# Tensor-engine synchronisation with the ScalarE preloads in the GRU recurrence loop

A Trainium2 kernel in raw Bass, reviewed for correctness before it was run.

## The reference

~~~python
import numpy as np
import jax
import jax.numpy as jnp
def _softmax(x, axis=-1):
    return jax.nn.softmax(x, axis=axis)
def _gelu(x):
    return jax.nn.gelu(x, approximate=True)
def _silu(x):
    return jax.nn.silu(x)
def _sigmoid(x):
    return jax.nn.sigmoid(x)
def _layernorm(x, axis=-1, eps=1e-05):
    m = jnp.mean(x, axis=axis, keepdims=True)
    v = jnp.var(x, axis=axis, keepdims=True)
    return (x - m) / jnp.sqrt(v + eps)
def _scatter_add(tgt, idx, src, axis=0):
    return tgt.at[idx].add(src)
def _segment_sum(src, seg, n):
    return jax.ops.segment_sum(src, seg, n)
kernel_name = 'mk_gnn_resnorm_d4_gnn_r8_b63580'
def setup_inputs(seed: int=0):
    np.random.seed(seed)
    _w = jnp.asarray
    def _rec_inputs():
        import jax
        import jax.numpy as jnp
        _gk = jax.random.key(seed)
        x = -8.776e-05 + 1 * jax.random.normal(jax.random.fold_in(_gk, 1), (1250, 512), jnp.float32)
        src = jax.random.randint(jax.random.fold_in(_gk, 2), (20000,), 0, 1250, jnp.int32)
        dst = jnp.minimum((1250 * jax.random.uniform(jax.random.fold_in(_gk, 3), (20000,)) ** 2.0).astype(jnp.int32), 9999)
        _o = jnp.argsort(dst, stable=True)
        src = src[_o]
        dst = dst[_o]
        edge_weight = jax.random.uniform(jax.random.fold_in(_gk, 13), (20000,), jnp.float32, 0.0, 0.999998)
        return (x, src, dst, edge_weight)
    x, src, dst, edge_weight = _rec_inputs()
    def _L0_gnn_setup():
        import jax, jax.numpy as jnp
        import numpy as np
        N, E = (1250, 80000)
        IN, HID, OUT = (512, 512, 512)
        def gcn_conv(x, edge_index, W, b, num_nodes):
            src, dst = (edge_index[0], edge_index[1])
            ones = jnp.ones((src.shape[0],), x.dtype)
            deg = jax.ops.segment_sum(ones, dst, num_segments=num_nodes) + 1.0
            inv = jax.lax.rsqrt(deg)
            h = x @ W
            norm = inv[src] * inv[dst]
            agg = jax.ops.segment_sum(h[src] * norm[:, None], dst, num_segments=num_nodes)
            agg = agg + h * (inv * inv)[:, None]
            return agg + b
        def gru(x_seq, W_ih, W_hh, b_ih, b_hh):
            H = W_hh.shape[1]
            pre_i = x_seq @ W_ih.T + b_ih
            def step(h, pi):
                ph = h @ W_hh.T + b_hh
                r = jax.nn.sigmoid(pi[:H] + ph[:H])
                z = jax.nn.sigmoid(pi[H:2 * H] + ph[H:2 * H])
                n = jnp.tanh(pi[2 * H:] + r * ph[2 * H:])
                h_new = (1.0 - z) * n + z * h
                return (h_new, h_new)
            h0 = jnp.zeros((H,), x_seq.dtype)
            _, ys = jax.lax.scan(step, h0, pre_i)
            return ys
        key = jax.random.key(seed)
        ks = jax.random.split(key, 8)
        x = jax.random.normal(ks[0], (N, IN), dtype=jnp.float32)
        edge_index = jax.random.randint(ks[1], (2, E), 0, N, dtype=jnp.int64)
        s = lambda fan: 1.0 / np.sqrt(fan)
        W1 = jax.random.normal(ks[2], (IN, HID), jnp.float32) * s(IN)
        b1 = jnp.zeros((HID,), jnp.float32)
        W2 = jax.random.normal(ks[3], (HID, OUT), jnp.float32) * s(HID)
        b2 = jnp.zeros((OUT,), jnp.float32)
        W_ih = jax.random.normal(ks[4], (3 * HID, OUT), jnp.float32) * s(HID)
        W_hh = jax.random.normal(ks[5], (3 * HID, HID), jnp.float32) * s(HID)
        b_ih = jnp.zeros((3 * HID,), jnp.float32)
        b_hh = jnp.zeros((3 * HID,), jnp.float32)
        W_fc = jax.random.normal(ks[6], (HID, OUT), jnp.float32) * s(HID)
        b_fc = jnp.zeros((OUT,), jnp.float32)
        return {'x': x, 'edge_index': edge_index, 'W1': W1, 'b1': b1, 'W2': W2, 'b2': b2, 'W_ih': W_ih, 'W_hh': W_hh, 'b_ih': b_ih, 'b_hh': b_hh, 'W_fc': W_fc, 'b_fc': b_fc}
    _L0_gnn_all = _L0_gnn_setup()
    _L0_gnn_in = {k: v for k, v in _L0_gnn_all.items() if k in ('W1', 'b1', 'W2', 'b2', 'W_ih', 'W_hh', 'b_ih', 'b_hh', 'W_fc', 'b_fc')}
    del _L0_gnn_all
    def _L1_gnn_setup():
        import jax, jax.numpy as jnp
        import numpy as np
        N = 1250
        E = 20000
        IN_C = 512
        HID = 512
        OUT_C = 512
        BN_EPS = 1e-05
        key = jax.random.key(seed)
        ks = jax.random.split(key, 8)
        x = jax.random.normal(ks[0], (N, IN_C), dtype=jnp.float32)
        src = jax.random.randint(ks[1], (E,), 0, N)
        off = jax.random.randint(ks[2], (E,), 1, N)
        dst = (src + off) % N
        edge_index = jnp.stack([src, dst]).astype(jnp.int64)
        W1 = jax.random.normal(ks[3], (IN_C, HID), dtype=jnp.float32) * (1.0 / np.sqrt(IN_C))
        b1 = jnp.zeros((HID,), dtype=jnp.float32)
        gamma = jnp.ones((HID,), dtype=jnp.float32)
        beta = jnp.zeros((HID,), dtype=jnp.float32)
        W2 = jax.random.normal(ks[4], (HID, OUT_C), dtype=jnp.float32) * (1.0 / np.sqrt(HID))
        b2 = jnp.zeros((OUT_C,), dtype=jnp.float32)
        return {'x': x, 'W1': W1, 'b1': b1, 'gamma': gamma, 'beta': beta, 'W2': W2, 'b2': b2, 'edge_index': edge_index}
    _L1_gnn_all = _L1_gnn_setup()
    _L1_gnn_in = {k: v for k, v in _L1_gnn_all.items() if k in ('W1', 'b1', 'gamma', 'beta', 'W2', 'b2')}
    del _L1_gnn_all
    def _L2_gnn_setup():
        import jax, jax.numpy as jnp
        import numpy as np
        N_NODES = 4096
        N_EDGES = 32768
        D = 512
        NUM_EXPERTS = 4
        TOP_K = 2
        LAYERS = 2
        key = jax.random.key(seed)
        ks = jax.random.split(key, 8)
        x = jax.random.normal(ks[0], (N_NODES, D), dtype=jnp.float32)
        edge_index = jax.random.randint(ks[1], (2, N_EDGES), 0, N_NODES, dtype=jnp.int64)
        s = 1.0 / np.sqrt(D)
        gate_W = jax.random.uniform(ks[2], (D, NUM_EXPERTS), jnp.float32, -s, s)
        gate_b = jax.random.uniform(ks[3], (NUM_EXPERTS,), jnp.float32, -s, s)
        Wl = jax.random.uniform(ks[4], (NUM_EXPERTS, LAYERS, D, D), jnp.float32, -s, s)
        bl = jax.random.uniform(ks[5], (NUM_EXPERTS, LAYERS, D), jnp.float32, -s, s)
        Wr = jax.random.uniform(ks[6], (NUM_EXPERTS, LAYERS, D, D), jnp.float32, -s, s)
        return {'x': x, 'gate_W': gate_W, 'gate_b': gate_b, 'Wl': Wl, 'bl': bl, 'Wr': Wr, 'edge_index': edge_index}
    _L2_gnn_all = _L2_gnn_setup()
    _L2_gnn_in = {k: v for k, v in _L2_gnn_all.items() if k in ('gate_W', 'gate_b', 'Wl', 'bl', 'Wr')}
    del _L2_gnn_all
    def _L3_gnn_setup():
        import jax, jax.numpy as jnp
        import numpy as np
        N_NODES = 6250
        N_EDGES = 100000
        M_IN = 512
        H_OUT = 512
        key = jax.random.key(seed)
        k1, k2, k3, k4, k5 = jax.random.split(key, 5)
        X = jax.random.normal(k1, (N_NODES, M_IN), dtype=jnp.float32)
        limit = float(np.sqrt(6.0 / (M_IN + H_OUT)))
        W = jax.random.uniform(k2, (M_IN, H_OUT), dtype=jnp.float32, minval=-limit, maxval=limit)
        edge_src = jax.random.randint(k3, (N_EDGES,), 0, N_NODES, dtype=jnp.int64 if jax.config.jax_enable_x64 else jnp.int32)
        edge_dst = jax.random.randint(k4, (N_EDGES,), 0, N_NODES, dtype=jnp.int64 if jax.config.jax_enable_x64 else jnp.int32)
        edge_vals = jax.random.uniform(k5, (N_EDGES,), dtype=jnp.float32, minval=0.0, maxval=1.0)
        return {'X': X, 'W': W, 'edge_src': edge_src, 'edge_dst': edge_dst, 'edge_vals': edge_vals}
    _L3_gnn_all = _L3_gnn_setup()
    _L3_gnn_in = {k: v for k, v in _L3_gnn_all.items() if k in ('W',)}
    del _L3_gnn_all
    return {'x': x, 'src': src, 'dst': dst, 'edge_weight': edge_weight, 'L0_gnn_W1': _L0_gnn_in['W1'], 'L0_gnn_b1': _L0_gnn_in['b1'], 'L0_gnn_W2': _L0_gnn_in['W2'], 'L0_gnn_b2': _L0_gnn_in['b2'], 'L0_gnn_W_ih': _L0_gnn_in['W_ih'], 'L0_gnn_W_hh': _L0_gnn_in['W_hh'], 'L0_gnn_b_ih': _L0_gnn_in['b_ih'], 'L0_gnn_b_hh': _L0_gnn_in['b_hh'], 'L0_gnn_W_fc': _L0_gnn_in['W_fc'], 'L0_gnn_b_fc': _L0_gnn_in['b_fc'], 'L1_gnn_W1': _L1_gnn_in['W1'], 'L1_gnn_b1': _L1_gnn_in['b1'], 'L1_gnn_gamma': _L1_gnn_in['gamma'], 'L1_gnn_beta': _L1_gnn_in['beta'], 'L1_gnn_W2': _L1_gnn_in['W2'], 'L1_gnn_b2': _L1_gnn_in['b2'], 'L2_gnn_gate_W': _L2_gnn_in['gate_W'], 'L2_gnn_gate_b': _L2_gnn_in['gate_b'], 'L2_gnn_Wl': _L2_gnn_in['Wl'], 'L2_gnn_bl': _L2_gnn_in['bl'], 'L2_gnn_Wr': _L2_gnn_in['Wr'], 'L3_gnn_W': _L3_gnn_in['W']}
def reference(x, src, dst, edge_weight, L0_gnn_W1, L0_gnn_b1, L0_gnn_W2, L0_gnn_b2, L0_gnn_W_ih, L0_gnn_W_hh, L0_gnn_b_ih, L0_gnn_b_hh, L0_gnn_W_fc, L0_gnn_b_fc, L1_gnn_W1, L1_gnn_b1, L1_gnn_gamma, L1_gnn_beta, L1_gnn_W2, L1_gnn_b2, L2_gnn_gate_W, L2_gnn_gate_b, L2_gnn_Wl, L2_gnn_bl, L2_gnn_Wr, L3_gnn_W):
    import jax
    import jax.numpy as jnp
    def _L0_gnn_ref(x, edge_index, W1, b1, W2, b2, W_ih, W_hh, b_ih, b_hh, W_fc, b_fc):
        import jax, jax.numpy as jnp
        import numpy as np
        N, E = (1250, 80000)
        IN, HID, OUT = (512, 512, 512)
        def gcn_conv(x, edge_index, W, b, num_nodes):
            src, dst = (edge_index[0], edge_index[1])
            ones = jnp.ones((src.shape[0],), x.dtype)
            deg = jax.ops.segment_sum(ones, dst, num_segments=num_nodes) + 1.0
            inv = jax.lax.rsqrt(deg)
            h = x @ W
            norm = inv[src] * inv[dst]
            agg = jax.ops.segment_sum(h[src] * norm[:, None], dst, num_segments=num_nodes)
            agg = agg + h * (inv * inv)[:, None]
            return agg + b
        def gru(x_seq, W_ih, W_hh, b_ih, b_hh):
            H = W_hh.shape[1]
            pre_i = x_seq @ W_ih.T + b_ih
            def step(h, pi):
                ph = h @ W_hh.T + b_hh
                r = jax.nn.sigmoid(pi[:H] + ph[:H])
                z = jax.nn.sigmoid(pi[H:2 * H] + ph[H:2 * H])
                n = jnp.tanh(pi[2 * H:] + r * ph[2 * H:])
                h_new = (1.0 - z) * n + z * h
                return (h_new, h_new)
            h0 = jnp.zeros((H,), x_seq.dtype)
            _, ys = jax.lax.scan(step, h0, pre_i)
            return ys
        h = jax.nn.relu(gcn_conv(x, edge_index, W1, b1, N))
        h = jax.nn.relu(gcn_conv(h, edge_index, W2, b2, N))
        h = gru(h, W_ih, W_hh, b_ih, b_hh)
        return h @ W_fc + b_fc
    def _L1_gnn_ref(x, W1, b1, gamma, beta, W2, b2, edge_index):
        import jax, jax.numpy as jnp
        import numpy as np
        N = 1250
        E = 20000
        IN_C = 512
        HID = 512
        OUT_C = 512
        BN_EPS = 1e-05
        n = x.shape[0]
        loops = jnp.arange(n, dtype=edge_index.dtype)
        src = jnp.concatenate([edge_index[0], loops])
        dst = jnp.concatenate([edge_index[1], loops])
        deg = jax.ops.segment_sum(jnp.ones_like(dst, dtype=x.dtype), dst, num_segments=n)
        dinv = jnp.where(deg > 0, deg ** (-0.5), 0.0)
        w = dinv[src] * dinv[dst]
        def agg(h):
            return jax.ops.segment_sum(w[:, None] * h[dst], src, num_segments=n)
        h = x @ W1 + b1
        h = agg(h)
        mu = jnp.mean(h, axis=0)
        var = jnp.var(h, axis=0)
        h = gamma * (h - mu) * jax.lax.rsqrt(var + BN_EPS) + beta
        h = jax.nn.relu(h)
        h = h @ W2 + b2
        h = agg(h)
        return h
    def _L2_gnn_ref(x, gate_W, gate_b, Wl, bl, Wr, edge_index):
        import jax, jax.numpy as jnp
        import numpy as np
        N_NODES = 4096
        N_EDGES = 32768
        D = 512
        NUM_EXPERTS = 4
        TOP_K = 2
        LAYERS = 2
        n = x.shape[0]
        src, dst = (edge_index[0], edge_index[1])
        gates = jax.nn.softmax(x @ gate_W + gate_b, axis=-1)
        top_v, top_i = jax.lax.top_k(gates, TOP_K)
        deg = jax.ops.segment_sum(jnp.ones((src.shape[0],), x.dtype), dst, num_segments=n)
        inv_deg = jnp.where(deg > 0, 1.0 / jnp.maximum(deg, 1.0), 0.0)[:, None]
        def sage_conv(h, W_l, b_l, W_r):
            aggr = jax.ops.segment_sum(h[src], dst, num_segments=n) * inv_deg
            return aggr @ W_l + b_l + h @ W_r
        expert_outs = []
        for e in range(NUM_EXPERTS):
            h = x
            for l in range(LAYERS):
                h = sage_conv(h, Wl[e, l], bl[e, l], Wr[e, l])
                h = jax.nn.relu(h)
            expert_outs.append(h)
        expert_outputs = jnp.stack(expert_outs, axis=1)
        sel = jnp.take_along_axis(expert_outputs, top_i[:, :, None], axis=1)
        out = jnp.sum(sel * top_v[:, :, None], axis=1)
        return out
    def _L3_gnn_ref(X, W, edge_src, edge_dst, edge_vals):
        import jax, jax.numpy as jnp
        import numpy as np
        N_NODES = 6250
        N_EDGES = 100000
        M_IN = 512
        H_OUT = 512
        Z = jnp.matmul(X, W)
        msg = Z[edge_src] * edge_vals[:, None]
        agg = jax.ops.segment_sum(msg, edge_dst, num_segments=X.shape[0])
        return jax.nn.relu(agg)
    edge_index = jnp.stack([src, dst])
    x = _layernorm(x + _L0_gnn_ref(x, edge_index, L0_gnn_W1, L0_gnn_b1, L0_gnn_W2, L0_gnn_b2, L0_gnn_W_ih, L0_gnn_W_hh, L0_gnn_b_ih, L0_gnn_b_hh, L0_gnn_W_fc, L0_gnn_b_fc), axis=-1)
    x = _layernorm(x + _L1_gnn_ref(x, L1_gnn_W1, L1_gnn_b1, L1_gnn_gamma, L1_gnn_beta, L1_gnn_W2, L1_gnn_b2, edge_index), axis=-1)
    x = _layernorm(x + _L2_gnn_ref(x, L2_gnn_gate_W, L2_gnn_gate_b, L2_gnn_Wl, L2_gnn_bl, L2_gnn_Wr, edge_index), axis=-1)
    x = _layernorm(x + _L3_gnn_ref(x, L3_gnn_W, src, dst, edge_weight), axis=-1)
    return x
_drawn_inputs = setup_inputs
def setup_inputs(seed=0):
    import zlib
    import numpy as np
    out = dict(_drawn_inputs(seed))
    spreads = {'L0_gnn_b1': (0.0, 0.1),
     'L0_gnn_b2': (0.0, 0.1),
     'L0_gnn_b_ih': (0.0, 0.1),
     'L0_gnn_b_hh': (0.0, 0.1),
     'L0_gnn_b_fc': (0.0, 0.1),
     'L1_gnn_b1': (0.0, 0.1),
     'L1_gnn_gamma': (1.0, 0.2),
     'L1_gnn_beta': (0.0, 0.1),
     'L1_gnn_b2': (0.0, 0.1)}
    factors = {'L2_gnn_gate_b': 4.168, 'L2_gnn_bl': 3.708}
    for name, (base, spread) in spreads.items():
        noise = np.random.default_rng([zlib.crc32(name.encode()), seed]).standard_normal(out[name].shape)
        drawn = base * np.exp(spread * noise) if base else spread * noise
        out[name] = jnp.asarray(drawn.astype(out[name].dtype))
    for name, factor in factors.items():
        out[name] = (out[name] * factor).astype(out[name].dtype)
    return out
~~~

## The kernel before

This version passed the check below.

Parts that the change does not touch are left out, as marked.

~~~python
from contextlib import ExitStack
import concourse.bass as bass
from concourse import mybir
ACT = mybir.ActivationFunctionType
ALU = mybir.AluOpType
AX = mybir.AxisListType
F32 = mybir.dt.float32
F16 = mybir.dt.float16
BF16 = mybir.dt.bfloat16
I32 = mybir.dt.int32
N, D, E = 1250, 512, 20000
P = 128
NP, NT = 125, 10
KT = D // P
EP, ET = 125, 160
EH = ET // 2
WD = 50
NW = N // WD
NCH = [(0, 417), (417, 834), (834, 1250)]
NE = 4
LN_EPS = 1e-5
HS = 4096.0
XS = 2.0 ** 10
US = 2.0 ** -15
EXACT = 2048.0
L2_STEPS = 35
WSLOT = KT * D
HOT = 1254
COPIES = 16
def layout(nc, io):
    ctx = ExitStack()
    with ctx:
        def sb(name, shape, dt=F32):
            return ctx.enter_context(nc.sbuf_tensor(name, shape, dt))
        def sem(name):
            return ctx.enter_context(nc.semaphore(name))
# ... lines 37 to 43 left out
        psum = ctx.enter_context(nc.psum_tensor("psum", [P, 8, 512], F32))
# ... lines 45 to 131 left out
        d_cnt = nc.dram_tensor("edge_counts", [NT, NP, N], F32, kind="Internal").ap()
        d_wt = nc.dram_tensor("edge_weights", [NT, NP, N], F32, kind="Internal").ap()
        d_adj = nc.dram_tensor("adj_rows", [NT, NP, N], F32, kind="Internal").ap()
        d_invdeg = nc.dram_tensor("invdeg", [P, N], F32, kind="Internal").ap()
# ... lines 136 to 197 left out
            sp.wait_ge(s("cnt_ready"), NT)
            l2_weights(0, 0)
            with sp.Fori(0, NE) as e:
                sp.wait_ge(s("ew0_split"), e + 1)
                l2_weights(e, 1)
                sp.wait_ge(s("eadd"), e * NT)
                sp.dma_start(l2_bias, io["bl1"][bass.ds(e, 1)].rearrange("e d -> (e d)").partition_broadcast(P)).then_inc(s("eb_in"), 16)
                sp.wait_ge(s("ew1_split"), e + 1)
                l2_weights(sp.snap((e + 1) % NE), 0)
            sp.wait_ge(s("ew0_split"), NE + 1)
            sp.dma_start(*w_rows(wslot(0), io["l3_W"])).then_inc(s("l3w_in"), 16)
            sp.wait_ge(s("eadd"), NE * NT)
            sp.wait_ge(s("wt_out"), 16)
            sp.dma_start(adj_v[0:NP], tiles(d_wt)).then_inc(s("wt_in"), 16)
            for t in range(NT):
                sp.wait_ge(s("final_ln"), t + 1)
                sp.dma_start(io["out"][t * NP:(t + 1) * NP], xr[0:NP, t]).then_inc(s("out_stored"), 16)
            sp.wait_ge(s("out_stored"), 16 * NT)
        @block.gpsimd
        def _(pool):
            pool.memset(ident[:], 0.0).then_inc(s("ident0"), 1)
            pool.memset(ones[:], 1.0).then_inc(s("const"), 1)
            pool.memset(zero_b, 0.0).then_inc(s("const"), 1)
            pool.memset(minus_half[:], -0.5).then_inc(s("const"), 1)
            pool.memset(big[:, N * 12:], 0.0).then_inc(s("const"), 1)
            pool.wait_ge(s("ident0"), 1)
            pool.affine_select(out=ident[:], in_=ident[:], compare_op=ALU.not_equal, fill=1.0, base=0,
                               pattern=[[-1, P]], channel_multiplier=1).then_inc(s("const"), 1)
            small = dict(allow_small_or_imprecise_dtypes=True)
            pool.iota(iota16, [[1, HOT]], base=0, channel_multiplier=0, **small).then_inc(s("const"), 1)
            pool.iota(pair_no[:, 0], [[1, EH]], base=1, channel_multiplier=0, **small).then_inc(s("const"), 1)
            pool.iota(pair_no[:, 1], [[-1, EH]], base=EH, channel_multiplier=0, **small).then_inc(s("const"), 1)
            pool.iota(w_lim, [[WD, 2]], base=0, channel_multiplier=WD, **small).then_inc(s("const"), 1)
            pool.wait_ge(s("deg1_col"), 1)
            pool.tensor_tensor(inv_col[0:NP], inv_col[0:NP], minus_half[0:NP, 0:1].to_broadcast([NP, NT]), ALU.pow).then_inc(s("inv_col_ready"), 1)
            pool.wait_ge(s("top_part"), 1)
            pool.partition_all_reduce(wmax[:, 7:8], wmax[:, 6:7], P, bass.bass_isa.ReduceOp.max).then_inc(s("top_all"), 1)
            for c in range(2):
                pool.sem_inc(s(f"gru_kept{c}"), 2)
            with pool.Fori(0, N // 2) as i:
                for u in range(2):
                    t = 2 * i + u
                    for c in range(2):
                        pool.wait_ge(s(f"gru_high{c}"), t + 2)
                        pool.wait_ge(s(f"gru_upd{c}"), t + 1)
                        new, start = (a.rearrange("p (j a) -> p j a", a=4) for a in (upd[:, 1 - u, c], upd_add[:, c]))
                        pool.tensor_tensor(start[:, :, 1:3], new[:, :, 2:3].broadcast_to([P, 2, 2]), signs[:].rearrange("p (j a) -> p j a", a=2), ALU.mult).then_inc(s(f"gru_fresh{c}"), 1)
                        pool.tensor_copy(r1[:, 2 * c:2 * c + 2, bass.ds(t, 1)], upd[:, 1 - u, c, 2:8:4]).then_inc(s(f"gru_kept{c}"), 1)
            def roots(n0, n1):
                for n in range(n0, n1):
                    p = slice(0, P) if NT <= n < NT + KT else slice(0, NP)
                    pool.wait_ge(s("var"), n + 1)
                    pool.tensor_tensor(mv[p, 2:3], mv[p, 2:3], minus_half[p, 0:1], ALU.pow).then_inc(s("root"), 1)
            roots(0, 2 * NT + KT)
            pool.wait_ge(s("top_part"), 2)
            pool.partition_all_reduce(cnt_top[:, 1:2], cnt_top[:, 0:1], P, bass.bass_isa.ReduceOp.max).then_inc(s("top_all"), 1)
            pool.wait_ge(s("top_part"), 3)
            pool.partition_all_reduce(top[:, 4:5], top[:, 5:6], P, bass.bass_isa.ReduceOp.max).then_inc(s("top_all"), 1)
            for n in range(2 * NE + 1):
                pool.wait_ge(s("top_part"), n + 4)
                pool.partition_all_reduce(top[:, 3:4], top[:, 2:3], P, bass.bass_isa.ReduceOp.max).then_inc(s("top_all"), 1)
            roots(2 * NT + KT, 4 * NT + KT)
        @block.tensor
        def _(pe):
            mm = nc.tensor.matmul
            def out_rows(i, bank0, done, stored, base=0):
                if i >= 4:
                    pe.wait_ge(s(stored), base + i - 3)
                return psum[:, bank0 + i % 4]
            def rows_product(name, bank0, cols, w, base=0, before=None):
                for t in range(NT):
                    if before:
                        before(t)
                    o = out_rows(t, bank0, None, f"{name}_stored", base)
                    for k in range(KT):
                        m = mm(o[0:NP], cols[:, k, t * NP:(t + 1) * NP], w[:, k], start=(k == 0), stop=(k == KT - 1))
                    m.then_inc(s(f"{name}_done"), 1)
            def agg_cols(name, bank0, rows, mat):
                i = 0
                for f in range(KT):
                    for n0, n1 in NCH:
                        o = out_rows(i, bank0, None, f"{name}_stored")
                        for t in range(NT):
                            m = mm(o[:, 0:n1 - n0], rows[0:NP, t, f * P:(f + 1) * P], mat[0:NP, t, n0:n1],
                                   start=(t == 0), stop=(t == NT - 1))
                        m.then_inc(s(f"{name}_done"), 1)
                        i += 1
            def turn(name, t, bank0):
                pe.wait_ge(s(f"{name}_ln"), t + 1)
                if t >= 4:
                    pe.wait_ge(s(f"{name}_turned"), t - 3)
                for k in range(KT):
                    m = nc.tensor.transpose(psum[:, bank0 + t % 4, k * NP:(k + 1) * NP], xr[0:NP, t, k * P:(k + 1) * P], ident[0:NP, 0:NP])
                m.then_inc(s(f"{name}_turn"), 1)
            pe.wait_ge(s("const"), 9)
            pe.wait_ge(s("plan"), 1)
            for a in range(3):
                for h in range(2):
                    m = nc.tensor.transpose(psum[0:EP, a, h * EH:(h + 1) * EH], e_stage[0:EH, a, h], ident[0:EH, 0:EH])
            m.then_inc(s("plan_turned"), 1)
            pe.wait_ge(s("plan"), 2)
            for a in range(2):
                m = mm(psum[0:NW, 3, a * EH:(a + 1) * EH], p_lim[:, a:a + 1].to_broadcast([EH, NW]), ident[0:EH, 0:EH],
                       start=True, stop=True, skip_group_check=True)
            m.then_inc(s("plan_turned"), 1)
            pe.wait_ge(s("plan"), 3)
            for a in range(2):
                m = mm(psum[0:1, 4, a * NW:(a + 1) * NW], span[0:NW, a:a + 1], ident[0:NW, 0:NW], start=True, stop=True, skip_group_check=True)
            m.then_inc(s("plan_turned"), 1)
            pe.wait_ge(s("plan"), 4)
            def window(w, u):
                blocks = pe.value_load(bounds[0:1, 1, bass.ds(w, 1)], min_val=1, max_val=EH)
                before = pe.value_load(bounds[0:1, 2, bass.ds(w, 1)], min_val=0, max_val=EH * (NW + 1))
                pe.wait_ge(s("win_read"), w + 1)
                for b in range(2):
                    mm(psum[:, 2 * u + b, 0:1], zero_b[0:NP, 0:P], zero_b[0:NP, 0:1], start=True, stop=False, skip_group_check=True)
                with pe.Fori(0, blocks) as j:
                    g = before + j
                    for h in range(2):
                        pe.wait_ge(s(f"hot_ready{h}"), g + 1)
                        for t in range(NT):
                            o = psum[:, 2 * u + t // 5, (t % 5) * 2 * WD:(t % 5 + 1) * 2 * WD]
                            for to, columns in ((o, slice(0, 2 * WD)), (o[:, WD:2 * WD], slice(2 * WD, 3 * WD)), (o[:, WD:2 * WD], slice(3 * WD, 4 * WD))):
                                m = mm(to, src_hot[0:EP, h, t * NP:t * NP + P], dst_hot[0:EP, h, columns], start=False, stop=False, skip_group_check=True)
                        m.then_inc(s(f"hot_used{h}"), 1)
                for b in range(2):
                    m = mm(psum[:, 2 * u + b, 0:1], zero_b[0:NP, 0:P], zero_b[0:NP, 0:1], start=False, stop=True, skip_group_check=True)
                m.then_inc(s("win_done"), 1)
            with pe.Fori(0, NW // 2) as i:
                for u in range(2):
                    window(2 * i + u, u)
            for w in range(NW // 2 * 2, NW):
                window(w, w % 2)
            pe.wait_ge(s("win_counts"), NW)
            for c, (n0, n1) in enumerate(NCH):
                for t in range(NT):
                    m = mm(psum[:, 4 + c, 0:n1 - n0], ones[0:NP], adj_v[0:NP, t, n0:n1], start=(t == 0), stop=(t == NT - 1))
                m.then_inc(s("deg"), 1)
            pe.wait_ge(s("xcols_in"), 16)
            pe.wait_ge(s("w1_in"), 16)
            pe.wait_ge(s("win_read"), NW + 2)
            pe.wait_ge(s("deg1"), 3)
            for t in range(NT):
                m = mm(psum[0:NP, 7, t:t + 1], inv_row[0:1, t * NP:(t + 1) * NP], ones[0:1, 0:1], start=True, stop=True, skip_group_check=True)
            m.then_inc(s("deg1_turn"), 1)
            def inv_everywhere(h1_tile):
                if h1_tile == 2:
                    pe.wait_ge(s("inv_col_ready"), 1)
                    for t in range(NT):
                        m = mm(psum[:, 4 + t // 4, (t % 4) * NP:(t % 4 + 1) * NP], inv_col[0:NP, t:t + 1].to_broadcast([NP, P]), ident[0:NP, 0:NP],
                               start=True, stop=True, skip_group_check=True)
                    m.then_inc(s("inv_rows"), 1)
            rows_product("h1", 0, r1, wslot(0), before=inv_everywhere)
            pe.wait_ge(s("h1_stored"), NT)
            pe.wait_ge(s("norm"), NT)
            agg_cols("conv1", 4, hn, adj_v)
            for d in range(NT):
                for q in range(3):
                    n = 3 * d + q
                    if n >= 4:
                        pe.wait_ge(s("tr_stored"), n - 3)
                    for t in range(4 * q, min(4 * q + 4, NT)):
                        m = nc.tensor.transpose(psum[0:NP, n % 4, (t - 4 * q) * NP:(t - 4 * q + 1) * NP], adj_v[0:NP, t, d * NP:(d + 1) * NP], ident[0:NP, 0:NP])
                    m.then_inc(s("tr_done"), 1)
            pe.wait_ge(s("conv1_stored"), 12)
            pe.wait_ge(s("w2_in"), 16)
            rows_product("h2", 4, r2, wslot(1))
            pe.wait_ge(s("h2_stored"), NT)
            pe.wait_ge(s("tr_stored"), 3 * NT)
            agg_cols("conv2", 0, hn, adj_v)
            pe.wait_ge(s("conv2_stored"), 12)
            i = 0
            for g in range(3):
                pe.wait_ge(s(f"wih_in{g}"), 16)
                for j in range(KT):
                    for n0, n1 in NCH:
                        o = out_rows(i, 4, None, "pre_stored")
                        for k in range(KT):
                            m = mm(o[:, 0:n1 - n0], wslot(g % 2)[:, k, j * P:(j + 1) * P], r1[:, k, n0:n1], start=(k == 0), stop=(k == KT - 1))
                        m.then_inc(s("pre_done"), 1)
                        i += 1
            pe.wait_ge(s("gru_init"), 1)
            pe.wait_ge(s("whh_split"), 3)
            every = ((0, 0), (0, 1), (1, 0), (1, 1))
            def gru_gate(u, c, kc, g, pieces=every, part=None):
                if part is None:
                    gru_gate(u, c, kc, g, pieces, 1)
                    return gru_gate(u, c, kc, g, pieces, 0)
                for j, k in pieces:
                    at = (4 if g == 2 else 3) * j
                    places = psum[:, 4 * c + g, 0:8 * COPIES].rearrange("p (r a) -> p r a", a=8)[:, :, at:at + 2 - part]
                    state = h16[:, u, kc, 8 * k + 6:8 * k + 8 - part]
                    m = mm(places, whh16[g][:, part, 2 * kc + k, (2 * c + j) * P:(2 * c + j + 1) * P],
                           state.unsqueeze(1).broadcast_to([P, COPIES, 2 - part]), start=(kc == 0 and j == 0 and k == 0 and part == 1),
                           stop=(kc == 1 and k == 1 and part == 0), skip_group_check=True)
                return m
            with pe.Fori(0, N // 2) as i:
                for u in range(2):
                    t = 2 * i + u
                    pe.wait_ge(s("gru_high0"), t + 1)
                    pe.wait_ge(s("gru_put_r0"), t + 1)
                    gru_gate(u, 0, 0, 0, part=1)
                    pe.wait_ge(s("gru_put_nz0"), t + 1)
                    gru_gate(u, 0, 0, 2, part=1)
                    gru_gate(u, 0, 0, 1, part=1)
                    pe.wait_ge(s("gru_low0"), t + 1)
                    for g in range(3):
                        gru_gate(u, 0, 0, g, part=0)
                    pe.wait_ge(s("gru_put_r1"), t + 1)
                    gru_gate(u, 1, 0, 0)
                    pe.wait_ge(s("gru_put_n1"), t + 1)
                    gru_gate(u, 1, 0, 2, every[:2])
                    pe.wait_ge(s("gru_high1"), t + 1)
                    for g in (0, 2):
                        gru_gate(u, 0, 1, g, part=1)
                    pe.wait_ge(s("gru_low1"), t + 1)
                    gru_gate(u, 0, 1, 0, part=0).then_inc(s("gru_r_mm0"), 1)
                    gru_gate(u, 0, 1, 1).then_inc(s("gru_z_mm0"), 1)
                    gru_gate(u, 0, 1, 2, part=0).then_inc(s("gru_n_mm0"), 1)
                    gru_gate(u, 1, 1, 0).then_inc(s("gru_r_mm1"), 1)
                    gru_gate(u, 1, 0, 2, every[2:])
                    gru_gate(u, 1, 1, 2).then_inc(s("gru_n_mm1"), 1)
                    pe.wait_ge(s("gru_put_z1"), t + 1)
                    gru_gate(u, 1, 0, 1)
                    gru_gate(u, 1, 1, 1).then_inc(s("gru_z_mm1"), 1)
            for c in range(2):
                pe.wait_ge(s(f"gru_kept{c}"), N + 2)
            for columns in ("r0", "nz0", "r1", "n1", "z1"):
                pe.wait_ge(s(f"gru_put_{columns}"), N + 1)
            pe.wait_ge(s("wfc_in"), 16)
            rows_product("fc", 4, r1, w_fc, before=lambda t: turn("fc", t - 3, 0) if t >= 3 else None)
            for t in range(NT - 3, NT):
                turn("fc", t, 0)
            pe.wait_ge(s("fc_turned"), NT)
            pe.wait_ge(s("l1w1_in"), 16)
            rows_product("l1h1", 4, r2, wslot(0))
            pe.wait_ge(s("l1h1_stored"), NT)
            pe.wait_ge(s("adj_in"), 16)
            agg_cols("l1agg", 0, hn, adj_v)
            pe.wait_ge(s("l1norm"), KT)
            pe.wait_ge(s("l1w2_in"), 16)
            rows_product("l1h2", 4, r1, wslot(1))
            pe.wait_ge(s("l1h2_stored"), NT)
            for d in range(NT):
                if d >= 3:
                    turn("l1out", d - 3, 4)
                o = out_rows(d, 0, None, "l1out_stored")
                for t in range(NT):
                    m = mm(o[0:NP], adj_v[0:NP, t, d * NP:(d + 1) * NP], hn[0:NP, t], start=(t == 0), stop=(t == NT - 1))
                m.then_inc(s("l1out_done"), 1)
            for t in range(NT - 3, NT):
                turn("l1out", t, 4)
            pe.wait_ge(s("l1out_turned"), NT)
            for t in range(NT):
                for k in range(KT):
                    m = mm(psum[0:NP, 0, t * NE:(t + 1) * NE], r1[:, k, t * NP:(t + 1) * NP], gate_w[:, k], start=(k == 0), stop=(k == KT - 1), skip_group_check=True)
            m.then_inc(s("logits"), 1)
            def mm_parts(o, a, b, start, stop):
                for i, (pa, pb) in enumerate(((0, 0), (0, 1), (1, 0))):
                    m = mm(o, a(pa), b(pb), start=start and i == 0, stop=stop and i == 2)
                return m
            pe.wait_ge(s("cnt_ready"), NT)
            pe.wait_ge(s("x_split"), NT)
            lo_runs = pe.value_load(has_lo[0:1, 0:1], min_val=0, max_val=1)
            def mm_counts(o, counts_left, counts, rows, start):
                def tile(t, c, start, stop):
                    for a in range(2):
                        left, right = (counts(t, c), rows(t, a)) if counts_left else (rows(t, a), counts(t, c))
                        m = mm(o, left, right, start=start and a == 0, stop=stop and a == 1)
                    return m
                for t in range(NT - 1):
                    tile(t, 0, start and t == 0, False)
                with pe.If(lo_runs):
                    for t in range(NT):
                        tile(t, 1, False, False)
                return tile(NT - 1, 0, False, True)
            i = 0
            for f in range(KT):
                for n0, n1 in NCH:
                    o = out_rows(i, 4, None, "aggx_stored")
                    m = mm_counts(o[:, 0:n1 - n0], False, lambda t, c: cnt16[0:NP, t, c, n0:n1], lambda t, a: rows16[0:NP, t, a, f * P:(f + 1) * P], True)
                    m.then_inc(s("aggx_done"), 1)
                    i += 1
            pe.wait_ge(s("aggx_stored"), 12)
            pe.wait_ge(s("x_split"), NT + KT + 1)
            pe.wait_ge(s("gates_read"), 1)
            with pe.Fori(0, NE // 2) as ei:
                for u in range(2):
                    e = 2 * ei + u
                    b0, b1 = (0, 4) if u == 0 else (4, 0)
                    pe.wait_ge(s("ew0_split"), e + 1)
                    i = 0
                    for f in range(KT):
                        for n0, n1 in NCH:
                            o = out_rows(i, b0, None, "layer1_stored", e * 12)[:, 0:n1 - n0]
                            for k in range(KT):
                                mm_parts(o, lambda a: l2w16[0][:, a, k, f * P:(f + 1) * P], lambda a: agg_x[k][:, a, n0:n1], k == 0, False)
                                m = mm_parts(o, lambda a: l2w16[1][:, a, k, f * P:(f + 1) * P], lambda a: r2_16[:, a, k, n0:n1], False, k == KT - 1)
                            m.then_inc(s("layer1_done"), 1)
                            i += 1
                    pe.wait_ge(s("layer1_split"), e * 12 + 12)
                    pe.wait_ge(s("ew1_split"), e + 1)
                    pe.wait_ge(s("eout_stored"), e * NT)
                    for t in range(NT):
                        o = out_rows(t, b1, None, "u_stored", e * NT)
                        for k in range(KT):
                            m = mm_parts(o[0:NP], lambda a: r1_16[:, a, k, t * NP:(t + 1) * NP], lambda a: l2w16[2][:, a, k], k == 0, k == KT - 1)
                        m.then_inc(s("u_done"), 1)
                    for d in range(NT):
                        if d >= 2:
                            pe.wait_ge(s("eout_stored"), e * NT + d - 1)
                        b = b0 + 2 * (d % 2)
                        for k in range(KT):
                            mm_parts(psum[0:NP, b], lambda a: r1_16[:, a, k, d * NP:(d + 1) * NP], lambda a: l2w16[3][:, a, k], k == 0, k == KT - 1)
                        if d == 0:
                            pe.wait_ge(s("u_stored"), e * NT + NT)
                        m = mm_counts(psum[0:NP, b + 1], True, lambda t, c: cnt16[0:NP, t, c, d * NP:(d + 1) * NP], lambda t, a: rows16[0:NP, t, a], True)
                        m.then_inc(s("eout_done"), 1)
            for t in range(NT):
                turn("l2", t, 0)
            pe.wait_ge(s("l2_turned"), NT)
            pe.wait_ge(s("l3w_in"), 16)
            rows_product("z", 4, r2, wslot(0))
            pe.wait_ge(s("z_stored"), NT)
            pe.wait_ge(s("wt_in"), 16)
            for d in range(NT):
                o = out_rows(d, 0, None, "l3_stored")
                for t in range(NT):
                    m = mm(o[0:NP], adj_v[0:NP, t, d * NP:(d + 1) * NP], hn[0:NP, t], start=(t == 0), stop=(t == NT - 1))
                m.then_inc(s("l3_done"), 1)
        @block.scalar
        def _(act):
            def take_cols(name, bank0, dst, func, bias=None, base=0, bias_at=None):
                i = 0
                for f in range(KT):
                    for n0, n1 in NCH:
                        act.wait_ge(s(f"{name}_done"), base + i + 1)
                        o = psum[:, bank0 + i % 4, 0:n1 - n0]
                        to = dst[f][:, n0:n1] if isinstance(dst, list) else dst[:, f, n0:n1]
                        if func is None:
                            m = nc.scalar.copy(to, o)
                        else:
                            m = nc.scalar.activation(to, o, func, bias=bias[:, f:f + 1])
                        m.then_inc(s(f"{name}_stored"), 1)
                        i += 1
            def take_rows(name, bank0, base=0):
                for t in range(NT):
                    act.wait_ge(s(f"{name}_done"), base + t + 1)
                    nc.scalar.copy(hn[0:NP, t], psum[0:NP, bank0 + t % 4]).then_inc(s(f"{name}_stored"), 1)
            def take_turned(name, bank0, to=r2):
                for t in range(NT):
                    act.wait_ge(s(f"{name}_turn"), t + 1)
                    nc.scalar.copy(to[:, :, t * NP:(t + 1) * NP], psum[:, bank0 + t % 4, 0:4 * NP].rearrange("p (k n) -> p k n", k=KT)).then_inc(s(f"{name}_turned"), 1)
            act.wait_ge(s("const"), 9)
            nc.scalar.copy(warm[:], ident[:, 0:1]).then_inc(s("warm"), 1)
            act.sem_inc(s("win_read"), 2)
            def take_window(w, u):
                acc = psum[0:NP, 2 * u:2 * u + 2, 0:10 * WD].rearrange("p b (t c) -> p b t c", c=2 * WD)
                act.wait_ge(s("win_done"), w + 1)
                for place, c0, done in ((adj_v, 0, "win_counts"), (wt_v, WD, "win_weights")):
                    to = place[0:NP, :, bass.ds(w * WD, WD)].rearrange("p (b t) c -> p b t c", b=2)
                    nc.scalar.copy(to, acc[:, :, :, c0:c0 + WD]).then_inc(s(done), 1)
                act.wait_ge(s("win_weights"), w + 1)
                act.sem_inc(s("win_read"), 1)
            with act.Fori(0, NW // 2) as i:
                for u in range(2):
                    take_window(2 * i + u, u)
            for w in range(NW // 2 * 2, NW):
                take_window(w, w % 2)
            take_rows("h1", 0)
            act.wait_ge(s("small_in"), 48)
            act.wait_ge(s("fc_bias_used"), 1)
            take_cols("conv1", 4, r2, ACT.Relu, b1c)
            take_rows("h2", 4)
            take_cols("conv2", 0, r1, ACT.Relu, b2c)
            act.wait_ge(s("gru_init"), 1)
            nc.scalar.activation(warm[:], scl[:, 1:2], ACT.Sigmoid).then_inc(s("warm"), 1)
            def put(t, c, g):
                columns = psum[:, 4 * c + 2, 3:8:4] if g == 2 else psum[:, 4 * c + g, 2:6:3]
                return nc.scalar.copy(columns, big[:, bass.ds(t * 12 + c * 6 + 2 * g, 2)])
            put(0, 0, 0).then_inc(s("gru_put_r0"), 1)
            put(0, 0, 1)
            put(0, 0, 2).then_inc(s("gru_put_nz0"), 1)
            for g in (0, 2, 1):
                put(0, 1, g).then_inc(s(f"gru_put_{'rzn'[g]}1"), 1)
            with act.Fori(0, N // 2) as i:
                for u in range(2):
                    t = 2 * i + u
                    def gate_r(c):
                        act.wait_ge(s(f"gru_r_sum{c}"), t + 1)
                        nc.scalar.activation(mul_n[:, c, 3:8:4], sum_rz[c][0][:, 2:6:3], ACT.Sigmoid).then_inc(s(f"gru_r{c}"), 1)
                    def gate_z(c):
                        act.wait_ge(s(f"gru_z_sum{c}"), t + 1)
                        nc.scalar.activation(upd_mul[:, c, 2:8:4], sum_rz[c][1][:, 2:6:3], ACT.Sigmoid).then_inc(s(f"gru_z{c}"), 1)
                    def gate_n(c):
                        act.wait_ge(s(f"gru_n_sum{c}"), t + 1)
                        nc.scalar.activation(upd_add[:, c, 0:8:4], sum_n[c][:, 3:8:4], ACT.Tanh).then_inc(s(f"gru_n{c}"), 1)
                    gate_r(0)
                    gate_z(0)
                    put(t + 1, 0, 0).then_inc(s("gru_put_r0"), 1)
                    gate_n(0)
                    gate_r(1)
# ... lines 600 to 1053 left out
def kernel(**inputs):
# ... lines 1055 to 1073 left out
    io = {k[3:]: nc.dram_tensor(k, x.shape, mybir.dt.from_np(x.dtype), kind="ExternalInput").ap() for k, x in arrays.items()}
    io["out"] = nc.dram_tensor("out", (N, D), F32, kind="ExternalOutput").ap()
# ... lines 1076 to 1079 left out
~~~

## The change

Each GRU step puts the input pre-activations into spare PSUM columns with ScalarE copies, while TensorE writes the recurrent products into neighbouring columns of the same banks. The change shortens the chain of waits that TensorE passes before the first reset-gate matmuls of a step, which lie on the serial path of 1250 steps. The wait on the new high half of the state is meant to carry the ordering, because that state is computed from a tanh that ScalarE issues after the reset-gate preload.

~~~diff
--- before.py
+++ after.py
@@ -394,9 +394,8 @@
             with pe.Fori(0, N // 2) as i:
                 for u in range(2):
                     t = 2 * i + u
                     pe.wait_ge(s("gru_high0"), t + 1)
-                    pe.wait_ge(s("gru_put_r0"), t + 1)
                     gru_gate(u, 0, 0, 0, part=1)
                     pe.wait_ge(s("gru_put_nz0"), t + 1)
                     gru_gate(u, 0, 0, 2, part=1)
                     gru_gate(u, 0, 0, 1, part=1)
~~~

## The check

The check is the build for the chip, then a run in the instruction-level simulator with its race detector on. The run must end, and the outputs must be finite and agree with the reference within bounds. The ways it can end:

A. it passes
B. a data race: two accesses to the same memory (SBUF, PSUM or DRAM) that nothing orders, a PSUM bank conflict among them
C. a semaphore race: a wait that different increments can meet, or an increment or clear that is not ordered with a wait and can change what the wait sees
D. deadlock or hang: instructions wait on each other for ever, whether the build finds the cycle, the simulator stops, or the run times out
E. NaN or inf turns up in an output or on the way
F. wrong values: finite, but they differ from the reference by more than the check allows
G. a read of memory that was never written or still holds another tile's data, or an access out of bounds
H. the build refuses the kernel: no space, an operand or instruction that the hardware rules do not allow, or a check of the builder such as low-precision accumulation
I. the chip stops the program with an error

## The review, before the run

The change drops `pe.wait_ge(s("gru_put_r0"), t + 1)`. The next instruction is now `gru_gate(u, 0, 0, 0, part=1)`, guarded only by `pe.wait_ge(s("gru_high0"), t + 1)`.

**What the wait protected.** For c=0, g=0, `put` writes `psum[:, 0, 2:6:3]`, which is columns 2 and 5 of bank 0. With part=1 the matmuls write columns 8r and 8r+3 of bank 0 for r = 0..15, on all 128 partitions. No byte is shared, but the bank and quadrants are. The Trainium skill's PSUM page says that ScalarE and TensorE writes to one bank and quadrant collide even at disjoint columns. The order therefore has to exist by bank.

**Trips t ≥ 1.** ScalarE issues `put(t + 1, 0, 0)` before `gate_n(0)` of step t. ScalarE is in order, and the kernel already relies on that: `put(0, 0, 1)` carries no increment and is covered by the following `put(0, 0, 2)`. The new state needs tanh, so `gru_high0` reaching t+2 should follow `gru_n0`, hence `gate_n(0)`, hence the put. That producer is in code left out, but the data flow requires it. The deleted wait is redundant here.

**Trip t = 0.** The put is the one before the loop, `put(0, 0, 0).then_inc(s("gru_put_r0"), 1)`. ScalarE reaches it after `act.wait_ge(s("gru_init"), 1)` and a Sigmoid warm-up. TensorE reaches its loop after `gru_init` ≥ 1, `whh_split` ≥ 3 and `gru_high0` ≥ 1.

The shown ScalarE code before its loop increments neither `whh_split` nor `gru_high0`, and ScalarE itself waits for `gru_init`. The first `gru_high0` must therefore come from initialising a zero state, not from any tanh. None of the three waits places TensorE after the put. ScalarE in turn waits for no GRU matmul before that put.

So the four matmuls of `gru_gate(0, 0, 0, 0, part=1)`, the first with `start=True`, and the ScalarE copy both write bank 0 in no order. The next wait, `gru_put_nz0` ≥ 1, would cover the put, but it stands after those matmuls. This is the place that deserves the least trust. Only an unseen dependence of the initial `gru_high0` or `whh_split` on the put would close it.

**Checked and found safe.**
- Readers of columns 2 and 5: the r sum follows `gru_r_mm0`. Before that TensorE passes `gru_put_nz0` ≥ t+1, which in ScalarE order covers the r put, on trip 0 too.
- Banks 1 and 2: both part=1 gates still follow `gru_put_nz0`.
- Banks 4, 5 and 6 keep `gru_put_r1`, `gru_put_n1` and `gru_put_z1`.
- A put for t+1 over bank 0 in use: `put(t + 1, 0, 0)` follows `gate_z(0)`, whose z sum follows the r and z products. This is unchanged.
- Earlier users of bank 0: `conv2_stored` ≥ 12 is awaited before the GRU, so the ScalarE reads of conv2 are over.
- Counts: `gru_put_r0` still gets one increment before the loop and one per step. The wait for N+1 after the loop is kept, so 1251 is reached and the fc stage is still ordered.
- Deadlock: removing a wait adds no cycle.
- Semaphores: there is no new increment or clear.
- Values: `start=True` clears written-bits and not data, and a ScalarE write does not change the bits. In a simulator that lets both writes land, the sums are the same in either order, so wrong values are unlikely to appear first.
- Shapes, dtypes and allocations are untouched, so the build should accept it.

The likely outcome is a report of unordered TensorE and ScalarE writes to PSUM bank 0 at the first GRU step. A pass would need a hidden ordering, or a detector that compares only bytes or actual overlap in time.

Chances: A 17%, B 77%, C 2%, D 1%, E 0.5%, F 1%, G 0.5%, H 0.5%, I 0.5%.

Forecast: B.

## The result

The version failed with a data race.

~~~text
PsumBankConflict: PSUM bank conflict (core 0): PE WRITE(psum) and the earlier Activation WRITE(psum) both use PSUM bank 0, partitions 0-31, and nothing orders them: the earlier instruction is Activation instruction #97 and engine PE is only synchronized with Activation instructions through #95. Two engines may not access one 2048-byte PSUM bank within the same 32-partition quadrant at the same time, reads included and whether or not their bytes overlap (here partitions 0-127 on Activation and 0-127 on PE): the bank is one single-ported RAM per partition and the hardware does not arbitrate. On trn2 the NEFF runs to completion and NRT reports TRAINIUM_NC_ERROR_TYPE_PSUM_COLLISION (NRT_EXEC_COMPLETED_WITH_ERR, code 1004), a colliding read can return corrupted data and a colliding Activation or DVE write is mostly dropped; measured for every pairing of a PE write, an Activation read or write and a DVE read or write in one block, clean across quadrants and across banks. Order the two with a semaphore wait, or put them on different banks. (neuron-cc's scheduler fences such pairs, in a pass concourse does not run; Tile serializes the accesses to each PSUM bank.)
Prior Instruction I-5153 : ACT TensorCopy out=[dt.float32@psum_set+2:[[4096, 128], [3, 2]]] in=[dt.float32@big_set:[[15012, 128], [1, 2]]]  update:S[gru_put_r0]++1
Current Instruction I-1416 :  PE Matmult wait:S[gru_high0]>=R[PE_tmp_1413] out=[dt.float32@psum_set:[[4096, 128], [8, 16]]] in=[dt.float16@h16_set+6:[[64, 128], [0, 16], [1, 1]], dt.float16@r2_set+2048:[[10000, 128], [1, 128]]] start_tensor_calc=True stop_tensor_calc=False tile_size=(128, 128) tile_position=(0, 0) 
~~~

## The repair

A later version passed the same check. Against the failing version:

~~~diff
--- before.py
+++ after.py
@@ -372,18 +372,19 @@
                 for j in range(KT):
                     for n0, n1 in NCH:
                         o = out_rows(i, 4, None, "pre_stored")
                         for k in range(KT):
                             m = mm(o[:, 0:n1 - n0], wslot(g % 2)[:, k, j * P:(j + 1) * P], r1[:, k, n0:n1], start=(k == 0), stop=(k == KT - 1))
                         m.then_inc(s("pre_done"), 1)
                         i += 1
             pe.wait_ge(s("gru_init"), 1)
             pe.wait_ge(s("whh_split"), 3)
+            pe.wait_ge(s("gru_put_r0"), 1)
             every = ((0, 0), (0, 1), (1, 0), (1, 1))
             def gru_gate(u, c, kc, g, pieces=every, part=None):
                 if part is None:
                     gru_gate(u, c, kc, g, pieces, 1)
                     return gru_gate(u, c, kc, g, pieces, 0)
                 for j, k in pieces:
                     at = (4 if g == 2 else 3) * j
                     places = psum[:, 4 * c + g, 0:8 * COPIES].rearrange("p (r a) -> p r a", a=8)[:, :, at:at + 2 - part]
                     state = h16[:, u, kc, 8 * k + 6:8 * k + 8 - part]
~~~

## Why

**The fault.** The change removed `pe.wait_ge(s("gru_put_r0"), t + 1)`. TensorE then enters a GRU step on `pe.wait_ge(s("gru_high0"), t + 1)` alone and issues `gru_gate(u, 0, 0, 0, part=1)`, which writes PSUM bank 0. ScalarE writes the same bank with the reset-gate preload `put`, into columns 2 and 5. The bytes differ, but the bank and the partitions are the same, so the two writes need an order.

**Which pair.** The prior instruction writes `psum_set+2` with step 3 and count 2, which is `psum[:, 0, 2:6:3]`. It reads `big_set` with no offset and updates `gru_put_r0`. That is `put(0, 0, 0).then_inc(s("gru_put_r0"), 1)`, the copy before ScalarE's loop.

The current instruction writes columns 0, 8, 16 and so on of bank 0. It reads `h16_set+6` and has `start_tensor_calc=True`. That is the piece j = 0, k = 0 of the part=1 reset gate with u = 0. It belongs to t = 0: later in that same step TensorE passes `pe.wait_ge(s("gru_put_nz0"), t + 1)`, whose increment follows this put in ScalarE order.

**The numbers #95 and #97.** Count ScalarE's copies and activations in program order:
- one warm-up copy: 1;
- two copies for each of 25 windows: 51;
- ten for h1: 61;
- twelve for conv1: 73;
- ten for h2: 83;
- twelve for conv2: 95.

The Sigmoid warm-up is #96 and `put(0, 0, 0)` is #97. TensorE's last link to ScalarE is `pe.wait_ge(s("conv2_stored"), 12)`, which is #95, exactly as the message says. `gru_init`, `whh_split` and the first `gru_high0` carry it no further. ScalarE itself waits for `gru_init` before #96, so that semaphore cannot vouch for #97.

**Why only the first step.** For the steps from t = 1 on, the preload is issued inside ScalarE's loop: `put(t + 1, 0, 0)` stands before `gate_n(0)` of step t. The new state needs that tanh, so the next `gru_high0` comes after the put. At t = 0 the state is the initial one and no tanh stands behind it. The removed wait was redundant on every trip but the first.

**The repair.** Its one line, `pe.wait_ge(s("gru_put_r0"), 1)` before the loop, makes TensorE wait for the completion of the put before the first matmul of the GRU loop. The increment sits on the copy itself, so this is a real order and a cure. The diff holds nothing else.

The per-step wait stays out in the repaired version, and that version passed with the race detector on. So the detector found no unordered pair in the later steps without it.

**Not settled.** The producer of `gru_high0` is in lines left out, so the exact chain through the tanh is inferred from the data flow and the passing run. No run shows by how much the put preceded the matmul in time.

## On a chip

It could do harm if the two writes fall together: the tool message and the Trainium skill's page "PSUM — Partial Sum Buffer" say that the run then ends with status 1004 and that a colliding ScalarE write is mostly dropped, even at disjoint columns of the bank. That could lose reset-gate pre-activations of the first GRU step. Whether they would overlap on a chip was not run.

## The review in hindsight

The review was right in letter, place and trip. The deciding step was to treat t = 0 apart from t ≥ 1: "None of the three waits places TensorE after the put." It reached this by asking what each remaining wait proves about ScalarE and by seeing that ScalarE itself waits for `gru_init`.

It also saw that the bytes are disjoint and that the order is needed by bank, and that `gru_put_nz0` "stands after those matmuls".

The origin of the first `gru_high0` was inferred from code left out. The review kept that doubt open and named the one hidden dependence that could have closed it. The report confirms that none existed: TensorE was synchronised only through the last conv2 activation.

## What to carry to other kernels

When a wait inside a loop is removed because another wait implies it, check the first trip separately: the implication may pass through work that only an earlier trip does, while the first value of the semaphore comes from initialisation. List what each remaining wait proves about the other engine at that point. For PSUM, ask for an order between any two engines by bank and 32-partition quadrant, even where the columns are disjoint. If only the first trip is uncovered, one wait before the loop can be enough, as the passing version shows.
